# A change to a kernel

A Trainium2 kernel in Tile. Each change is traced through the code before it is run; then its result is given, and at the end why.

## The inputs

From the reference program:

~~~python
kernel_name = 'mk_gnn_ffn_d1_gnn_r16_15f1ed'
~~~

The reference program's inputs, by name, type and shape:

~~~text
x: float32 [3125, 256]
src: int32 [50000]
dst: int32 [50000]
L0_gnn_W: float32 [256, 2048]
L0_gnn_att_src: float32 [8, 256]
L0_gnn_att_dst: float32 [8, 256]
L0_gnn_bias: float32 [256]
L0_ffn_router_w: float32 [8, 256]
L0_ffn_w1: float32 [8, 256, 256]
L0_ffn_b1: float32 [8, 256]
L0_ffn_w2: float32 [8, 256, 256]
L0_ffn_b2: float32 [8, 256]
~~~

## The kernel

This version passes the check below. Parts that the changes do not touch are left out, as marked.

~~~python
from contextlib import ExitStack
import concourse.bass as bass
import concourse.tile as tile
from concourse import mybir
from concourse._compat import with_exitstack
F32 = mybir.dt.float32
BF16 = mybir.dt.bfloat16
I32 = mybir.dt.int32
U32 = mybir.dt.uint32
AF = mybir.ActivationFunctionType
ALU = mybir.AluOpType
AX = mybir.AxisListType
PSUM = bass.MemoryType.PSUM
DRAM = bass.MemoryType.DRAM
P = 128
N = 3125
C = 256
# ... lines 18 to 20 left out
NT = 25
NP = NT * P
LAST = N - (NT - 1) * P
R = 100
# ... lines 25 to 31 left out
EXP = 8
EPS = 1e-5
BIG = 1e30
PARTS = ((0, 8), (8, 18), (18, NT))
PE_HEADS = 3
COMB = -(-NT // 4)
FIRST = 21
EVEN = 96
XG = ((0, 5), (5, 10), (10, 15), (15, 20), (20, NT))
XE = 3
RG = ((0, 7), (7, 13), (13, 19), (19, 23), (23, NT))
SUP = 25
CPS = K // SUP
HALF = CPS // 2
Q = 4
SEQ = tuple(range(1, SUP)) + (0,)
QW = 32
REAL = -(-E // P)
CX = C + H
IC = 20
SLOT = IC + 2
CROSS = SUP * P
NONE = CROSS + K
NRES = 3712
# ... lines 56 to 61 stand in the diff
def general_gnn(ctx, tc, xs, key, W, att_src, att_dst, bias_b, res, res_row, cst):
    nc = tc.nc
    V, S, G, T = nc.vector, nc.scalar, nc.gpsimd, nc.tensor
    ident, below, prev_m, next_m, ones, col, col_b, row, eps = cst
    dram = ctx.enter_context(tc.tile_pool(name="gdram", bufs=1, space=DRAM))
    h_tab = dram.tile([NP, F], F32, name="h_tab")
    part = dram.tile([EP + 1, C], F32, name="part")
    as_tab = dram.tile([NP, H], F32, name="as_tab")
    ad_first = dram.tile([EP + NP, H], F32, name="ad_first")
    edge = ctx.enter_context(tc.tile_pool(name="g_edge", bufs=1))
# ... lines 72 to 77 left out
    srcT = edge.tile([P, J * R], I32, name="srcT")
    fT = edge.tile([P, J * R], F32, name="fT")
    carry = edge.tile([P, J * R], F32, name="carry")
    first_row = edge.tile([P, NT], I32, name="first_row")
    part_row = edge.tile([P, NT], I32, name="part_row")
# ... lines 83 to 86 left out
    wk = ph1.enter_context(tc.tile_pool(name="g_wk", bufs=1))
    wk2 = ph1.enter_context(tc.tile_pool(name="g_wk2", bufs=1))
    ps1 = ph1.enter_context(tc.tile_pool(name="g_ps1", bufs=1, space=PSUM))
    def split(shift, mask, name):
        i = wk.tile([R, L], I32, name="field_i")
        f = wk.tile([R, L], F32, name=name)
        V.tensor_scalar(i, key, shift, mask, op0=ALU.logical_shift_right, op1=ALU.bitwise_and)
        V.tensor_copy(f, i)
        return f
    def to_chunks(t, dest):
        p = ps1.tile([P, J, R], F32, name="tp", bufs=2)
        for j in range(J):
            T.transpose(p[:, j, :], t[:, j * P:(j + 1) * P], ident[:R, :R])
# ... lines 100 to 106 left out
    for i, att in enumerate((att_src, att_dst)):
        attb = wk2.tile([P, F], F32, name="attb")
        nc.sync.dma_start(attb, bass.AP(tensor=att.tensor, offset=att.offset, ap=[[0, P], [1, F]]))
        for kc in range(2):
            tmp = wk2.tile([P, F], F32, name="wtmp")
            V.tensor_mul(tmp, W_sb[:, kc, :], attb)
            V.tensor_reduce(vatt[:, kc, i * H:(i + 1) * H], tmp.rearrange("p (h c) -> p h c", h=H),
                            axis=AX.X, op=ALU.add)
# ... lines 115 to 117 left out
    rs = wk.tile([P, NT], F32, name="ln_rs")
    for t in range(NT):
        V.bn_stats(st[:, t, :], xs[:, t, :])
        V.bn_aggr(mv[:, t, :], st[:, t, :])
    S.activation(rs, mv[:, :, 1], AF.Sqrt, bias=eps)
    V.reciprocal(rs, rs)
    pa = ps1.tile([P, NT, 2 * H], F32, name="pa")
    for t in range(NT):
        xn = wk2.tile([P, C], F32, name="xn", bufs=3)
        V.tensor_scalar(xn, xs[:, t, :], mv[:, t, 0:1], rs[:, t:t + 1], op0=ALU.subtract, op1=ALU.mult)
        p = ps1.tile([P, 2, P], F32, name="tp", bufs=2)
        for kc in range(2):
            T.transpose(p[:, kc, :], xn[:, kc * P:(kc + 1) * P], ident)
        S.copy(xnT[:, :, t * P:(t + 1) * P], p)
# ... lines 132 to 135 left out
    for c in range(J * R):
        G.indirect_dma_start(out=al_src[:, c, :], out_offset=None, in_=as_tab,
                             in_offset=bass.IndirectOffsetOnAxis(ap=srcT[:, c:c + 1], axis=0))
# ... lines 139 to 153 left out
    V.tensor_scalar(dd, dd, 1.0, None, op0=ALU.add)
# ... lines 155 to 161 left out
    V.tensor_scalar(pen_f, nf, 1.0, BIG, op0=ALU.subtract, op1=ALU.mult)
    whole = wk.tile([R, 2], F32, name="whole")
# ... lines 164 to 169 left out
    V.tensor_scalar(pen_row, nf_row, 1.0, BIG, op0=ALU.subtract, op1=ALU.mult)
    at = wk.tile([R, L], F32, name="at")
    at_i = wk.tile([R, L], I32, name="field_i")
    G.iota(at_i, pattern=[[1, L]], base=0, channel_multiplier=0)
# ... lines 174 to 179 left out
    V.tensor_tensor_scan(first, begin, begin, initial=0.0, op0=ALU.max, op1=ALU.max)
# ... lines 181 to 189 left out
    V.scalar_tensor_tensor(cpos, cpos, 1.0, nf0, op0=ALU.add, op1=ALU.mult)
    V.tensor_scalar(cpos, cpos, 1.0, None, op0=ALU.subtract)
    pc = ps1.tile([P, J, R], F32, name="tp", bufs=2)
# ... lines 193 to 222 left out
    has = wk.tile([P, NT], F32, name="has")
    V.tensor_scalar(has, count, 0.0, None, op0=ALU.is_gt)
    node_i = wk.tile([P, NT], I32, name="node_i")
    G.iota(node_i, pattern=[[P, NT]], base=EP, channel_multiplier=1)
# ... lines 227 to 236 left out
    V.tensor_scalar(end_i, t1, 1.0, 0.0, op0=ALU.subtract, op1=ALU.max)
    V.tensor_scalar(end_i, end_i, 7, 7, op0=ALU.logical_shift_right, op1=ALU.logical_shift_left)
# ... lines 239 to 241 left out
    V.scalar_tensor_tensor(part_row, none, float(EP), t1, op0=ALU.mult, op1=ALU.add)
# ... lines 243 to 247 left out
    for t in range(NT):
        ins = G.indirect_dma_start(out=ad_first, out_offset=bass.IndirectOffsetOnAxis(ap=first_row[:, t:t + 1], axis=0),
                                   in_=asad[:, t, H:], in_offset=None)
        tc.declare_no_dep(ins.ins, group="ad", reason="every node has a row of its own")
        tc.add_to_no_dep_group("ad", ins.ins)
    ph1.close()
    with tc.tile_pool(name="g_soft", bufs=1) as sp, tc.tile_pool(name="g_soft2", bufs=2) as sp2, \
            tc.tile_pool(name="g_psL", bufs=2, space=PSUM) as psL:
# ... lines 256 to 260 left out
        def run_scan(dest, val, d0, row0, op0, op1, initial, back=False):
# ... lines 262 to 264 left out
            ends = sp2.tile([R, H], F32, name="ends")
# ... lines 266 to 309 left out
    with tc.tile_pool(name="g_msg", bufs=3) as mp, tc.tile_pool(name="g_psM", bufs=6, space=PSUM) as psM:
        pk = None
        VH = H - PE_HEADS
        for k in range(K):
            c = (k % J) * R + k // J
            hg = mp.tile([P, F], F32, name="hg", bufs=6)
            G.indirect_dma_start(out=hg, out_offset=None, in_=h_tab,
                                 in_offset=bass.IndirectOffsetOnAxis(ap=srcT[:, c:c + 1], axis=0))
# ... lines 318 to 334 left out
        for t in range(NT):
            g = mp.tile([P, C], F32, name="gn")
            G.indirect_dma_start(out=g, out_offset=None, in_=part,
                                 in_offset=bass.IndirectOffsetOnAxis(ap=part_row[:, t:t + 1], axis=0))
            V.tensor_add(g, g, bias_b)
            nc.sync.dma_start(res[t * P:(t + 1) * P, :], g)
        G.iota(res_row, pattern=[[P, NT]], base=0, channel_multiplier=1)
@with_exitstack
def gnn_ffn_kernel(ctx: ExitStack, tc: tile.TileContext, x, src, dst, W, att_src, att_dst, bias,
                   router_w, w1, b1, w2, b2, out):
    nc = tc.nc
    V, S, G, T = nc.vector, nc.scalar, nc.gpsimd, nc.tensor
    const = ctx.enter_context(tc.tile_pool(name="const", bufs=1))
    keep = ctx.enter_context(tc.tile_pool(name="keep", bufs=1))
    dram = ctx.enter_context(tc.tile_pool(name="dram", bufs=1, space=DRAM))
    xn_tab = dram.tile([NP, CX], F32, name="xn_tab")
    ad_tab = dram.tile([NP + QW, H], F32, name="ad_tab")
    res = dram.tile([NRES, C], F32, name="res")
# ... lines 353 to 360 left out
    xin = x_in.enter_context(tc.tile_pool(name="xin", bufs=1, side="right"))
    late = ctx.enter_context(tc.tile_pool(name="late", bufs=1))
# ... lines 363 to 385 left out
    nc.sync.dma_start(bias_b, bass.AP(tensor=bias.tensor, offset=bias.offset, ap=[[0, P], [1, C]]))
    xs = xin.tile([P, NT, C], F32, name="xs")
# ... lines 388 to 397 left out
    G.iota(diff, pattern=[[1, P]], base=0, channel_multiplier=-1)
    ident = const.tile([P, P], F32, name="ident")
    V.tensor_scalar(ident, diff, 0.0, None, op0=ALU.is_equal)
    below = const.tile([P, P], F32, name="below")
    V.tensor_scalar(below, diff, 0.0, None, op0=ALU.is_gt)
    prev_m = const.tile([P, P], F32, name="prev_m")
    V.tensor_scalar(prev_m, diff, 1.0, None, op0=ALU.is_equal)
    next_m = const.tile([P, P], F32, name="next_m")
    V.tensor_scalar(next_m, diff, -1.0, None, op0=ALU.is_equal)
    corner = const.tile([P, P], F32, name="corner")
    V.tensor_scalar(corner, diff, float(P - 1), None, op0=ALU.is_equal)
    ones = const.tile([P, P], F32, name="ones")
    V.memset(ones, 1.0)
    col_i = const.tile([P, P], I32, name="col_i")
    G.iota(col_i, pattern=[[1, P]], base=0, channel_multiplier=0)
# ... lines 413 to 416 left out
    row_i = const.tile([P, 1], I32, name="row_i")
    G.iota(row_i, pattern=[[0, 1]], base=0, channel_multiplier=1)
    row = const.tile([P, 1], F32, name="row")
    V.tensor_copy(row, row_i)
    is_node = const.tile([P, 1], F32, name="is_node")
    V.tensor_scalar(is_node, row, float(LAST), None, op0=ALU.is_lt)
    eps = const.tile([P, 1], F32, name="eps")
    V.memset(eps, EPS)
    G.memset(xs[:, NT - 1, :], 0.0)
    ddf = ein.tile([R, L], F32, name="ddf")
    V.tensor_copy(ddf, dcur)
    before = psA.tile([R, 1], F32, name="before")
# ... lines 429 to 433 left out
    V.tensor_reduce(violr, viol, axis=AX.X, op=ALU.add)
    pv = psA.tile([1, 1], F32, name="pv")
    T.matmul(pv, violr, ones[:R, 0:1], start=True, stop=True)
    flag = ein.tile([1, 1], I32, name="flag")
    V.tensor_scalar(flag, pv, 0.0, None, op0=ALU.is_gt)
    V.scalar_tensor_tensor(key, dcur, 4096.0, scur, op0=ALU.mult, op1=ALU.add)
    early.close()
    unsorted = nc.values_load(flag[0:1, 0:1], min_val=0, max_val=1)
    with tc.If(unsorted > 0):
        with tc.tile_pool(name="srt", bufs=1) as srt, tc.tile_pool(name="srt2", bufs=2) as srt2, \
                tc.tile_pool(name="srtp", bufs=1, space=PSUM) as srtp, \
                tc.tile_pool(name="srtd", bufs=1, space=DRAM) as srtd:
            digit_i = srt.tile([R, L], I32, name="digit_i")
# ... lines 447 to 450 left out
            pos_i = srt.tile([R, L], I32, name="pos_i")
            cnt = srt.tile([R, 64], F32, name="cnt")
            tot = srt.tile([R, 64], F32, name="tot")
            base = srt.tile([R, 64], F32, name="base")
            for n_pass, (shift, mask) in enumerate(((12, 63), (18, 63))):
                buf = srtd.tile([EP, 1], I32, name=f"sorted{n_pass}")
                V.tensor_scalar(digit_i, key, shift, mask, op0=ALU.logical_shift_right, op1=ALU.bitwise_and)
                V.tensor_copy(digit, digit_i)
                for b in range(64):
                    oh = srt2.tile([R, L], F32, name="oh")
                    V.tensor_scalar(oh, digit, float(b), None, op0=ALU.is_equal)
                    V.tensor_reduce(cnt[:, b:b + 1], oh, axis=AX.X, op=ALU.add)
# ... lines 463 to 466 left out
                V.tensor_tensor_scan(base, zero[:, :64], tot, initial=-1.0, op0=ALU.add, op1=ALU.add)
                V.tensor_sub(base, base, tot)
                V.tensor_add(base, base, pb[:, 0, :])
                V.memset(pos, 0.0)
                for b in range(64):
                    oh = srt2.tile([R, L], F32, name="oh")
                    cs = srt2.tile([R, L], F32, name="cs")
                    V.tensor_scalar(oh, digit, float(b), None, op0=ALU.is_equal)
                    V.tensor_tensor_scan(cs, zero, oh, initial=base[:, b:b + 1], op0=ALU.add, op1=ALU.add)
                    V.tensor_mul(cs, cs, oh)
                    V.tensor_add(pos, pos, cs)
                V.tensor_copy(pos_i, pos)
                for t in range(L):
                    ins = G.indirect_dma_start(
                        out=buf, out_offset=bass.IndirectOffsetOnAxis(ap=pos_i[:, t:t + 1], axis=0),
                        in_=key[:, t:t + 1], in_offset=None)
                    tc.declare_no_dep(ins.ins, group=f"sort{n_pass}", reason="every edge has a place of its own")
                    tc.add_to_no_dep_group(f"sort{n_pass}", ins.ins)
                nc.sync.dma_start(key, buf.rearrange("(r l) o -> r (l o)", l=L))
    edge_in.close()
# ... lines 487 to 495 stand in the diff
        nc.sync.dma_start(b1_sb, b1)
# ... lines 497 to 503 stand in the diff
    chain_b = chain_p[:, :2 * K].rearrange("p (k s) -> p k s", s=2)
    pen_p = edge.tile([H, 2 * K + 1], F32, name="pen_p")
    thru_b = edge.tile([P, K], F32, name="thru_b")
    base_b = edge.tile([P, K], F32, name="base_b")
    last_b = edge.tile([P, K], F32, name="last_b")
    off_s = edge.tile([1, K], I32, name="off_s")
    node = edge.tile([P, NT], F32, name="node")
    k0f = edge.tile([P, NT], F32, name="k0f")
    k0_i = edge.tile([P, NT], I32, name="k0_i")
# ... lines 513 to 520 left out
    wk = ph1.enter_context(tc.tile_pool(name="wk", reuse_waits="tile", bufs=1))
    wk2 = ph1.enter_context(tc.tile_pool(name="wk2", reuse_waits="tile", bufs=2))
    wx = ph1.enter_context(tc.tile_pool(name="wx", reuse_waits="tile", bufs=1))
    wx2 = ph1.enter_context(tc.tile_pool(name="wx2", reuse_waits="tile", bufs=2))
    ps1 = ph1.enter_context(tc.tile_pool(name="ps1", reuse_waits="tile", bufs=1, space=PSUM))
# ... lines 526 to 529 left out
    def split(shift, mask, plus, name):
        i = wk.tile([R, L], I32, name="field_i", bufs=2)
        f = wk.tile([R, L], F32, name=name)
        V.tensor_scalar(i, key, shift, mask, op0=ALU.logical_shift_right, op1=ALU.bitwise_and)
# ... lines 534 to 541 left out
    def to_chunks(t, dest):
        p = ps1.tile([P, J, R], F32, name="tc")
        for j in range(J):
            T.transpose(p[:, j, :], t[:, j * P:(j + 1) * P], ident[:R, :R])
        nat = wk2.tile([P, R, J], F32, name="nat")
        S.copy(nat, p.rearrange("p j r -> p r j"))
        nat = nat.rearrange("p r j -> p (r j)").rearrange("p (z b i) -> p z b i", z=2, i=HALF)
        for z, d in enumerate(in_groups(dest)):
# ... lines 550 to 552 left out
    rs = wk.tile([P, NT], F32, name="ln_rs")
# ... lines 554 to 557 left out
    def stats_of(a, b):
        for t in range(a, b):
            V.bn_stats(st[:, t, :], xs[:, t, :])
            V.bn_aggr(mv[:, t, :], st[:, t, :])
    def root(a, b):
        S.activation(rs[:, a:b], mv[:, a:b, 1], AF.Sqrt, bias=eps)
    def normed(a, b, engine=G):
        V.reciprocal(rs[:, a:b], rs[:, a:b])
        for t in range(a, b):
            engine.tensor_scalar(xn[:, t, :C], xs[:, t, :], mv[:, t, 0:1], rs[:, t:t + 1], op0=ALU.subtract, op1=ALU.mult)
    xT, wT = [], {}
    def turned(a, b):
        for t in range(a, b):
            p = ps1.tile([P, 2, P], F32, name="tp", bufs=2)
            for kc in range(2):
                T.transpose(p[:, kc, :], xs[:, t, kc * P:(kc + 1) * P], ident)
            xT.append(wx.tile([P, 2, P], F32, name=f"xT{t}"))
            S.copy(xT[t], p)
    def turn_w(h):
        wT[h] = wx2.tile([P, 2, 2, P], F32, name="wT")
        p = ps1.tile([P, 2, 2, P], F32, name="wp", bufs=2)
        for half in range(2):
            for kc in range(2):
                o = h * C + half * P
                T.transpose(p[:, half, kc, :], W_sb[:, kc, o:o + P], ident)
        S.copy(wT[h], p)
    def att_times_w(h):
        for half in range(2):
            T.matmul(pv, att_h[:, half, h, :], wT[h][:, half].rearrange("p k c -> p (k c)"),
                     start=(h + half == 0), stop=((h, half) == (H - 1, 1)))
    for a, b in XG[XE:]:
        load_x(a, b, nc.sync)
    flg = wk.tile([R, J, 4, P], F32, name="flg")
    goes = wk.tile([R, L], F32, name="goes")
    G.memset(flg[:, :, 0, 0:1], 0.0)
    G.memset(flg[:, :, 1, P - 1:P], 0.0)
# ... lines 594 to 599 stand in the diff
    head_i = edge.tile([R, J], I32, name="head_i")
    nf = wk.tile([R, L], F32, name="nf")
    pt = ps1.tile([P, 2, 2 * H], F32, name="pm")
    for half in range(2):
        T.transpose(pt[:, half, :], att[:, half * P:(half + 1) * P], ident[:2 * H, :2 * H])
    turned(*XG[0])
    V.memset(att_h, 0.0)
    for i in range(2):
        V.tensor_copy(att_h.rearrange("p a h x -> p a (h x)")[:, :, i * H:i * H + (H - 1) * (2 * H + 1) + 1:2 * H + 1],
                      pt[:, :, i * H:(i + 1) * H])
# ... lines 610 to 614 left out
    def runs():
# ... lines 616 to 618 left out
        V.tensor_tensor(nf[:, 1:], dd[:, 1:], dd[:, :L - 1], op=ALU.is_equal)
        V.tensor_tensor(nf[:, 0:1], dd[:, 0:1], pn[:R, 0:1], op=ALU.is_equal)
        V.tensor_tensor(head[:, 2, J - 1:J], dd[:, L - 1:L], pn[:R, 1:2], op=ALU.is_equal)
        V.tensor_scalar(head_i, by_chunk(dd)[:, :, 0], 1.0, float(H), op0=ALU.subtract, op1=ALU.mult)
    def flags():
        S.copy(flg[:, :, 0, 1:], by_chunk(nf)[:, :, 1:])
        S.copy(flg[:, :, 1, :P - 1], by_chunk(nf)[:, :, 1:])
# ... lines 626 to 632 left out
    def from_first():
        V.tensor_tensor(by_chunk(drel), by_chunk(dd), by_chunk(dd)[:, :, 0:1].to_broadcast([R, J, P]), op=ALU.subtract)
# ... lines 635 to 645 left out
        V.tensor_tensor_scan(rank, goes, fresh, initial=0.0, op0=ALU.mult, op1=ALU.add)
# ... lines 647 to 653 left out
    def labels():
        thru4 = wk.tile([R, J], F32, name="thru4")
        V.scalar_tensor_tensor(thru4, nr[:, :, 0], 1.0, cin[:, :, 0], op0=ALU.is_equal, op1=ALU.mult)
# ... lines 657 to 659 left out
        V.scalar_tensor_tensor(by_chunk(is_a), by_chunk(rank), 1.0, cin.to_broadcast([R, J, P]),
                               op0=ALU.is_equal, op1=ALU.mult)
        is_b = wk.tile([R, L], F32, name="is_b")
        V.tensor_tensor(by_chunk(is_b), by_chunk(rank), nr.to_broadcast([R, J, P]), op=ALU.is_equal)
        V.tensor_mul(by_chunk(is_b), by_chunk(is_b), thru4[:, :, None].to_broadcast([R, J, P]))
        V.scalar_tensor_tensor(by_chunk(lab), by_chunk(rank), 1.0, cin.to_broadcast([R, J, P]),
                               op0=ALU.subtract, op1=ALU.subtract)
        V.scalar_tensor_tensor(is_a, is_a, float(IC + 1), lab, op0=ALU.mult, op1=ALU.add)
        V.tensor_scalar(lab, lab, -1.0, float(IC + 1), op0=ALU.mult, op1=ALU.add)
        V.tensor_mul(lab, lab, is_b)
        V.tensor_add(lab, lab, is_a)
    def constants():
        V.tensor_copy(kcol, kcol_i)
        tgt_i = wk.tile([P, 1], I32, name="tgt_i")
        V.tensor_scalar(tgt_i, row_i, 5, None, op0=ALU.logical_shift_right)
        tgt = wk.tile([P, 1], F32, name="tgt")
        V.tensor_copy(tgt, tgt_i)
        V.scalar_tensor_tensor(slot_m, tgt, float(-QW), row, op0=ALU.mult, op1=ALU.add)
        for g in range(4):
            V.tensor_scalar(mask[:, g], col[:, :CPS, None].to_broadcast([P, CPS, H]), float(J * g), tgt,
# ... lines 680 to 683 left out
    G.iota(kcol_i, pattern=[[1, K]], base=0, channel_multiplier=0)
    G.iota(node_i, pattern=[[P, NT]], base=1, channel_multiplier=1)
# ... lines 686 to 723 left out
    V.tensor_reduce(mean, pv, axis=AX.X, op=ALU.add)
    V.tensor_scalar(mean, mean, 1.0 / C, None, op0=ALU.mult)
    V.tensor_scalar(v16, pv, mean, None, op0=ALU.subtract)
    pt = ps1.tile([P, 2, 2 * H], F32, name="pm")
# ... lines 728 to 747 left out
    thru, inner, begun, off, over = (fresh_row(n) for n in ("thru", "inner", "begun", "off", "over"))
    V.scalar_tensor_tensor(thru, nr, 1.0, cin, op0=ALU.is_equal, op1=ALU.mult)
# ... lines 750 to 758 left out
    V.tensor_tensor_scan(off, carry7, inner, initial=0.0, op0=ALU.mult, op1=ALU.add)
    lows = off[:, :K // 2].rearrange("o (b i) -> o b i", i=HALF)[:, ::-1, HALF - 1:HALF]
    highs = off[:, K // 2:].rearrange("o (b i) -> o b i", i=HALF)
    V.tensor_tensor(highs, highs, lows.to_broadcast([1, SUP, HALF]), op=ALU.add)
    V.tensor_scalar(over, off, float(P), None, op0=ALU.is_gt)
    V.scalar_tensor_tensor(over, inner, float(IC), over, op0=ALU.is_gt, op1=ALU.add)
    V.scalar_tensor_tensor(over, dlast, float(QW - 1), over, op0=ALU.is_gt, op1=ALU.add)
    badf = fresh_row("badf", 1)
    V.tensor_reduce(badf, over, axis=AX.X, op=ALU.add)
    V.tensor_scalar(bad_i, badf, 0.0, None, op0=ALU.is_gt)
    V.tensor_sub(off, off, inner)
    V.tensor_scalar(off, off, float(P), None, op0=ALU.min)
# ... lines 771 to 794 left out
    with tc.tile_pool(name="msg1", reuse_waits="tile", bufs=1) as m1:
        msg = ctx.enter_context(ExitStack())
        mp = msg.enter_context(tc.tile_pool(name="msg", reuse_waits="tile", bufs=2))
# ... lines 798 to 803 left out
        pm = psM.enter_context(tc.tile_pool(name="psM", reuse_waits="tile", bufs=1, space=PSUM))
# ... lines 805 to 808 left out
        def fetch(b):
            g = []
            for i in range(CPS):
                if in_use(b, i // HALF):
                    if i % Q == 0:
                        g.append(mp.tile([P, Q, CX], F32, name="g", bufs=10))
                    c = b * CPS + i
                    G.indirect_dma_start(out=g[-1][:, i % Q, :], out_offset=None, in_=xn_tab,
                                         in_offset=bass.IndirectOffsetOnAxis(ap=srcS[:, c:c + 1], axis=0))
# ... lines 818 to 841 left out
        def logits(g, oh, bd):
# ... lines 843 to 848 left out
            pt = pm.tile([n_t, P], F32, name="pt")
# ... lines 850 to 902 left out
        def rows_out(pw, row0, engine=None, n=P):
# ... lines 904 to 923 left out
        def chunk_rows():
            for t in range(NT):
                if t % 8 == 0:
                    rows.append(scrap()[:, :8 * P].rearrange("p (t q) -> p t q", q=P)[:, :min(8, NT - t), :])
                G.indirect_dma_start(out=rows[-1][:, t % 8, :], out_offset=None, in_=dd_d,
                                     in_offset=bass.IndirectOffsetOnAxis(ap=k0_i[:, t:t + 1], axis=0))
# ... lines 930 to 935 left out
            p8 = pm.tile([H, 4, SUP * 4], F32, name=("pt", "pa")[i0 // 4 % 2])
# ... lines 937 to 953 left out
        def weight_sum(m8, l8p, a8, b8):
# ... lines 955 to 957 left out
            ends = by_slot(a8)[:, :, 0]
# ... lines 959 to 969 left out
        for j in range(J):
            G.indirect_dma_start(out=adw[:, j, :], out_offset=None, in_=nodes8,
                                 in_offset=bass.IndirectOffsetOnAxis(ap=head_i[:, j:j + 1], axis=0))
# ... lines 973 to 1047 left out
        pm = psT.enter_context(tc.tile_pool(name="psT", reuse_waits="tile", bufs=1, space=PSUM))
# ... lines 1049 to 1060 left out
        with tc.tile_pool(name="tail", reuse_waits="tile", bufs=1) as tp:
            def node_rows():
# ... lines 1063 to 1069 left out
                has = tp.tile([P, NT], F32, name="has")
# ... lines 1071 to 1082 left out
                total = tp.tile([P, NT], F32, name="total")
                V.tensor_copy(total, pr[:, 2, :])
                nth = tp.tile([P, NT], F32, name="nth")
# ... lines 1086 to 1089 left out
                V.scalar_tensor_tensor(k1, k1, float(CROSS), nth, op0=ALU.add, op1=ALU.subtract)
                V.tensor_mul(k1, k1, cross)
                V.tensor_add(nth, nth, k1)
                V.tensor_scalar(nth, nth, float(NONE), None, op0=ALU.subtract)
                V.tensor_mul(nth, nth, has)
                V.tensor_scalar(res_row, nth, float(NONE), None, op0=ALU.add)
# ... lines 1096 to 1098 left out
            def weighted(kc, h):
                V.tensor_tensor(flat(kc, h), flat(kc, h), pcs[h][:, :, :K], op=ALU.mult)
                zk = zb[:, kc, h]
                G.tensor_add(zk[:, 1:, 0], zk[:, 1:, 0], zk[:, :K - 1, 1])
# ... lines 1103 to 1108 left out
            ws, steps = {}, node_rows()
            for h in range(2, H):
                ws[h] = tp.tile([P, 2, K], F32, name=f"w{h}")
                nc.sync.dma_start(ws[h].rearrange("p z a -> p (z a)"),
                                  bass.AP(tensor=part_w.tensor, offset=part_w[h:h + 1, :].offset, ap=[[0, P], [1, 2 * K]]))
            xs2 = ctx.enter_context(tc.tile_pool(name="xs2", reuse_waits="tile", bufs=1, side="right"))
            xs = xs2.tile([P, NT, C], F32, name="xs")
            for a, b in ((0, 6), (6, 12), (12, 18), (18, NT - 1)):
                nc.sync.dma_start(xs[:, a:b, :], rows_of(x, a, b))
            G.memset(xs[:, NT - 1, :], 0.0)
            for p0, p1 in ((0, LAST // 16 * 16), (LAST // 16 * 16, LAST)):
                nc.sync.dma_start(xs[p0:p1, NT - 1, :], x[(NT - 1) * P + p0:(NT - 1) * P + p1, :])
# ... lines 1121 to 1127 left out
            for i in range(CPS):
                if i == 6:
                    next(steps)
                    weighted(0, 0)
                if i == 12:
                    next(steps)
                    weighted(1, 0)
                times_w(zs[(SUP - 1) % 2], i, pw[1], True)
            rows_out(pw[1], SEQ[-1] * P, S)
            next(steps)
# ... lines 1138 to 1140 left out
            todo = [(kc, h) for h in range(H) for kc in range(2)]
            for n, (kc, h) in enumerate(todo):
                if kc == 0 and h >= 2:
                    pcs.append(pm.tile([P, 2, 512], F32, name="pc", bufs=2))
                    S.copy(pcs[h][:, :, :K], ws[h])
                if n >= 2:
                    weighted(kc, h)
                if n:
                    joined(*todo[n - 1])
            joined(*todo[-1])
            for m in range(J):
                rows_out(pw[m], CROSS + m * R, (S, V)[m % 2], R)
            psT.close()
        first.close()
    fast.close()
    bad = nc.values_load(bad_i[0:1, 0:1], min_val=0, max_val=1)
    with tc.If(bad > 0):
        general_gnn(tc, xs, key, W, att_src, att_dst, bias_b, res, res_row,
                    (ident, below, prev_m, next_m, ones, col, col_b, row, eps))
    fin = ctx.enter_context(tc.tile_pool(name="fin", reuse_waits="tile", bufs=1))
    fin2 = ctx.enter_context(tc.tile_pool(name="fin2", reuse_waits="tile", bufs=2))
# ... lines 1162 to 1171 stand in the diff
    G.memset(comb, 0.0)
    rwT = fin.tile([P, 2, EXP], F32, name="rwT")
    pt = psF.tile([P, 2, EXP], F32, name="tp")
    for kc in range(2):
        T.transpose(pt[:, kc, :], rw_in[:, kc * P:(kc + 1) * P], ident[:EXP, :EXP])
    V.tensor_copy(rwT, pt)
    def keep_warm(n):
# ... lines 1179 to 1184 stand in the diff
    V.tensor_scalar(below_m, below, 1.0, None, op0=ALU.subtract)
    st = fin.tile([P, NT, 6], F32, name="ln_st")
    mv = fin.tile([P, NT, 2], F32, name="ln_mv")
    rs = fin.tile([P, NT], F32, name="ln_rs")
    c0 = fin.tile([P, NT], F32, name="c0")
    c1 = fin.tile([P, NT], F32, name="c1")
    place = [fin.tile([P, NT], I32, name=f"place{i}") for i in range(2)]
    gate = [fin.tile([P, NT], F32, name=f"gate{i}") for i in range(2)]
    prs = [psF.tile([P, C], F32, name=name, bufs=n)[:, :(b - a) * EXP].rearrange("p (t e) -> p t e", e=EXP)
           for (a, b), (name, n) in zip(PARTS, (("py", 2), ("py", 2), ("pr", 1)))]
    goes_on = []
    for i, (a, b) in enumerate(PARTS):
        goes_on.append(fin.tile([P, EXP, b - a], F32, name=f"goes_on{i}"))
        V.memset(goes_on[i], 1.0)
# ... lines 1199 to 1205 stand in the diff
        S.activation(rs[:, a:b], mv[:, a:b, 1], AF.Sqrt, bias=eps)
    def scale(a, b):
        V.reciprocal(rs[:, a:b], rs[:, a:b])
        V.scalar_tensor_tensor(c0[:, a:b], mv[:, a:b, 0], -1.0, rs[:, a:b], op0=ALU.mult, op1=ALU.mult)
    turned, copied = [], []
    def router():
        if copied:
            t, tokT = copied.pop()
            i = next(i for i, (a, b) in enumerate(PARTS) if a <= t < b)
            for kc in range(2):
                T.matmul(prs[i][:, t - PARTS[i][0], :], tokT[:, kc, :], rwT[:, kc, :], start=(kc == 0), stop=(kc == 1))
    def copy_out():
        if turned:
            t, p = turned.pop()
            tokT = fin2.tile([P, 2, P], F32, name="tokT", bufs=3)
            S.copy(tokT, p)
            router()
# ... lines 1223 to 1229 stand in the diff
            copy_out()
            turned.append((t, p))
        if any(b == e for _, e in PARTS):
            copy_out()
            router()
    def with_input(t):
        S.activation(xs[:, t, :], xs[:, t, :], AF.Identity, bias=c0[:, t:t + 1], scale=c1[:, t:t + 1])
    class Route:
        def __init__(self, i):
            self.i, (self.a, self.b) = i, PARTS[i]
            self.n, self.nt = self.b - self.a, expert_tiles(self.a, self.b)
            self.wide = [P, self.n, EXP]
            self.red, self.prob, self.tmp = self.new("red", [P, self.n]), self.new("prob"), self.new("tmp")
        def new(self, name, shape=None, dt=F32):
            return fin.tile(shape or self.wide, dt, name=f"{name}{self.i}")
        def spread(self, v):
            return v[:, :, None].to_broadcast(self.wide)
        def exps(self):
            p = prs[self.i]
            V.tensor_reduce(self.red, p, axis=AX.X, op=ALU.max)
            V.tensor_tensor(self.prob, p, self.spread(self.red), op=ALU.subtract)
            S.activation(self.prob, self.prob, AF.Exp)
        def places(self):
            a, b, n, red, prob, tmp, spread, new = self.a, self.b, self.n, self.red, self.prob, self.tmp, self.spread, self.new
            V.tensor_reduce(red, prob, axis=AX.X, op=ALU.add)
# ... lines 1255 to 1262 left out
            for q in range(2):
                v = left if q else prob
                V.tensor_reduce(big[q], v, axis=AX.X, op=ALU.max)
# ... lines 1266 to 1268 left out
                V.tensor_tensor(is_big, is_big, desc[:, None, :].to_broadcast(self.wide), op=ALU.mult)
                yield
                V.tensor_reduce(red, is_big, axis=AX.X, op=ALU.max)
                yield
                V.tensor_tensor(oh[q], is_big, spread(red), op=ALU.is_equal)
# ... lines 1274 to 1281 left out
            pq = psF.tile([P, 2, n * EXP], F32, name="pq", bufs=1)
# ... lines 1283 to 1287 left out
            tot, cum, size, ends = new("tot", [P, EXP, n]), new("cum", [P, EXP, n]), new("size", [P, EXP]), new("ends", [P, EXP])
            self.ends = ends
            size_i = new("size_i", [P, EXP], I32)
# ... lines 1291 to 1295 left out
            V.tensor_scalar(size_i, cum[:, :, n - 1], float(P - 1), None, op0=ALU.add)
# ... lines 1297 to 1299 left out
            V.tensor_tensor_scan(ends, ones[:, :EXP], size, initial=0.0, op0=ALU.mult, op1=ALU.add)
            yield
            V.tensor_sub(size, ends, size)
            at = new("at")
            V.tensor_add(at, cum.rearrange("p e t -> p t e"), pq[:, 0, :].rearrange("p (t e) -> p t e", e=EXP))
            yield
            V.scalar_tensor_tensor(at, size[:, None, :].to_broadcast(self.wide), float(P), at, op0=ALU.mult, op1=ALU.add)
            yield
            rowf = new("rowf", [P, n])
            for q in range(2):
                V.tensor_mul(tmp, at, oh[q])
# ... lines 1311 to 1316 stand in the diff
                for q in range(2):
                    ins = G.indirect_dma_start(
                        out=xd[self.i], out_offset=bass.IndirectOffsetOnAxis(ap=place[q][:m, t:t + 1], axis=0),
                        in_=tok_all[:m, t, :], in_offset=None)
                    tc.declare_no_dep(ins.ins, group=f"xd{self.i}", reason="every token has a row of its own")
                    tc.add_to_no_dep_group(f"xd{self.i}", ins.ins)
            yield
        def owners(self):
            nt, new = self.nt, self.new
            own, sel = new("own", [P, nt]), new("sel", [P, nt])
            self.own_i = new("own_i", [P, nt], I32)
            V.memset(own, 0.0)
            for e in range(EXP - 1):
                V.scalar_tensor_tensor(own, col[:, :nt], self.ends[:, e:e + 1], own, op0=ALU.is_ge, op1=ALU.add)
                yield
            V.tensor_copy(self.own_i, own)
            yield
            V.tensor_scalar(sel, own, row, None, op0=ALU.is_equal)
            pb = psF.tile([P, 2, nt], F32, name="pq", bufs=1)
            for f in range(2):
                T.matmul(pb[:, f, :], b1_sb[:, f * P:(f + 1) * P], sel[:EXP, :], start=True, stop=True)
            yield "bias"
# ... lines 1339 to 1342 left out
        def gates(self):
# ... lines 1344 to 1349 left out
            for q in range(2):
                V.tensor_mul(gate[q][:, a:b], self.big[q], red)
                d = tmp if q else comb[:, a:b, :EXP]
                yield
                V.tensor_mul(d, self.oh[q], self.spread(gate[q][:, a:b]))
                yield
            V.tensor_add(comb[:, a:b, :EXP], comb[:, a:b, :EXP], tmp)
            yield
    def at_once(steps, to=""):
        for x in steps:
            if x == to:
                break
    routes = [Route(i) for i in range(len(PARTS))]
    S.activation(rs[:, 0:1], eps, AF.Sqrt)
# ... lines 1364 to 1366 left out
    scale(0, 2)
# ... lines 1368 to 1371 left out
    scale(2, 5)
# ... lines 1373 to 1377 left out
    scale(5, 8)
# ... lines 1379 to 1382 left out
    scale(8, 11)
    routes[0].exps()
    tokens(8, 11)
    steps = routes[0].places()
    at_once(steps, "counts")
    add_stats(12, 13)
    at_once(steps)
# ... lines 1390 to 1393 left out
    scale(11, 14)
# ... lines 1395 to 1398 left out
    at_once(owners, "bias")
    scale(14, 18)
# ... lines 1401 to 1406 left out
    scale(18, NT)
    tokens(18, 21)
    steps = routes[1].places()
    at_once(steps, "counts")
    tokens(21, NT)
    at_once(steps)
    routes[2].exps()
    V.tensor_scalar(c1, rs, 1.0, None, op0=ALU.add)
    keep_warm(8)
    def later():
        yield from routes[1].owners()
        yield from routes[2].places()
        yield from routes[0].gates()
        yield from routes[2].owners()
        yield from routes[1].gates()
        yield from routes[2].gates()
    tiles = [(i, j) for i, (a, b) in enumerate(PARTS) for j in range(expert_tiles(a, b))]
    ends = [sum(expert_tiles(a, b) for a, b in PARTS[:i + 1]) for i in range(len(PARTS))]
    n_load, xt, xT, w1_t, w2_t, gT, regs = 4, {}, {}, {}, {}, {}, {}
# ... lines 1426 to 1432 stand in the diff
        if j % 8 == 0:
            nt = expert_tiles(*PARTS[i])
            _, regs[engine] = nc.values_load_multi_w_load_instructions(
                routes[i].own_i[0:1, j:min(j + 8, nt)], engines=[engine], min_val=0, max_val=EXP - 1,
                skip_runtime_bounds_check_because="a count of at most seven comparisons")
        return regs[engine][j % 8]
    def turn(n):
        if n < len(tiles):
            w1_t[n] = fin2.tile([P, 1, 2 * C], F32, name="w1_t", bufs=3)
            V.tensor_copy(w1_t[n], wa[:, bass.ds(expert_of(n, DVE_), 1), :])
            w2_t[n] = fin2.tile([P, 1, 2 * C], F32, name="w2_t", bufs=4)
            S.copy(w2_t[n], wb[:, bass.ds(expert_of(n, ACT_), 1), :])
            pt = psF.tile([P, 2, P], F32, name="tp")
            for kc in range(2):
                T.transpose(pt[:, kc, :], xt[n][:, kc * P:(kc + 1) * P], ident)
            xT[n] = fin2.tile([P, 2, P], F32, name="xT", bufs=3)
            V.tensor_copy(xT[n], pt)
    def up(n):
        if n < len(tiles):
            i, j = tiles[n]
            ph = psF.tile([P, 2, P], F32, name="ph")
            for f in range(2):
                for kc in range(2):
                    T.matmul(ph[:, f, :], w1_t[n][:, 0, kc * C + f * P:kc * C + (f + 1) * P], xT[n][:, kc, :],
                             start=(kc == 0), stop=(kc == 1))
            gT[n] = fin2.tile([P, 2, P], F32, name="gT", bufs=3)
            for f in range(2):
                S.activation(gT[n][:, f, :], ph[:, f, :], AF.Gelu, bias=routes[i].bias_t[:, f, j:j + 1])
    def down(n):
        if n >= 0:
            i, j = tiles[n]
# ... lines 1464 to 1483 stand in the diff
        T.matmul(pb, cT[t // 4][s, :], b2_sb[s, :], start=True, stop=True)
        V.tensor_add(xs[:, t, :], xs[:, t, :], pb)
    def store(t):
        m = rows_at(t)
        m0 = m // 16 * 16
        nc.sync.dma_start(out[t * P:t * P + m0, :], xs[:m0, t, :])
# ... lines 1490 to 1496 stand in the diff
    for n in range(len(tiles) + 1):
        load(n + n_load)
        turn(n + 1)
        up(n)
# ... lines 1501 to 1507 stand in the diff
        if n % 2 and inputs:
# ... lines 1509 to 1538 stand in the diff
def kernel(**inputs):
    import numpy as _np
    import concourse.bacc as _bacc
    import concourse.tile as _tile
    from concourse import mybir as _mybir
    from concourse.bass_utils import run_bass_kernel_spmd as _run
    nc = _bacc.Bacc("TRN2", target_bir_lowering=False, num_devices=1)
    arrays, args = {}, []
    for name in _INS:
        a = _np.ascontiguousarray(inputs[name])
        arrays[f"in_{name}_dram"] = a
        args.append(nc.dram_tensor(f"in_{name}_dram", a.shape, _mybir.dt.from_np(a.dtype), kind="ExternalInput").ap())
    for i, (shape, dtype) in enumerate(_OUTS):
        dt = _mybir.dt.from_np(_np.dtype(dtype))
        args.append(nc.dram_tensor(f"out_{i}_dram", shape, dt, kind="ExternalOutput").ap())
# ... lines 1554 to 1558 left out
~~~

## The check

Each version is built for the chip and then run in the instruction-level simulator with its race detector on. The run must end, and the outputs must be finite and agree with the reference within bounds. A version can fail by a data race, a semaphore race, a deadlock, NaN or inf, wrong values, a read of memory that it has not written, or a refusal by the build. The simulator fills memory that was never written with NaN and refuses most reads of bytes that still belong to an earlier tile. Tile gives a tile its slot at its first write; tiles of one tag take their slots in the order in which the code first writes them, while other ready work may be reordered; a deadlock over slots is found when the kernel is built.

## Change 1, to the kernel above

~~~diff
--- before.py
+++ after.py
@@ -56,6 +56,9 @@
 def expert_tiles(a, b):
     pairs = 2 * (min(b * P, N) - a * P)
     return (pairs + EXP * (P - 1)) // P
+CY = C + 2
+MOST = max(b - a for a, b in PARTS)
+ROWS = expert_tiles(0, MOST) * P
 def rows_of(ap, n0, n1):
     return ap[n0 * P:n1 * P, :].rearrange("(t p) c -> p t c", p=P)
 @with_exitstack
@@ -487,9 +490,9 @@
     b2_sb = late.tile([P, C], F32, name="b2_sb")
     b1_sb = late.tile([EXP, C], F32, name="b1_sb")
     rw_in = late.tile([EXP, C], F32, name="rw_in")
-    zrow = late.tile([P, C], F32, name="zrow")
-    xd = [dram.tile([expert_tiles(a, b) * P, C], F32, name=f"xd{i}") for i, (a, b) in enumerate(PARTS)]
-    yd = [dram.tile([expert_tiles(a, b) * P, C], F32, name=f"yd{i}") for i, (a, b) in enumerate(PARTS)]
+    zrow = late.tile([P, CY], F32, name="zrow")
+    xd = [dram.tile([expert_tiles(a, b) * P, CY], F32, name=f"xd{i}") for i, (a, b) in enumerate(PARTS)]
+    yd = [dram.tile([ROWS + 2 * MOST * P, C], F32, name=f"yd{i}") for i in range(len(PARTS))]
     def load_late():
         for x in range(4):
             nc.sync.dma_start(b2_sb[32 * x:32 * x + EXP, :], b2)
@@ -497,7 +500,7 @@
         nc.sync.dma_start(rw_in, router_w)
         for i, (a, b) in enumerate(PARTS):
             nc.sync.dma_start(xd[i].rearrange("(t p) c -> p t c", p=P),
-                              zrow[:, None, :].to_broadcast([P, expert_tiles(a, b), C]))
+                              zrow[:, None, :].to_broadcast([P, expert_tiles(a, b), CY]))
     srcS = edge.tile([P, K], I32, name="srcS")
     labS = edge.tile([P, K], F32, name="labS")
     chain_p = edge.tile([P, 2 * K + 1], F32, name="chain_p")
@@ -594,6 +597,7 @@
     G.memset(goes, 1.0)
     G.memset(by_chunk(goes)[:, :, 0:1], 0.0)
     G.memset(zrow, 0.0)
+    G.memset(zrow[:, C:], -1.0)
     nc.sync.dma_start(res[NONE:, :], bias_b[:NRES - NONE, :])
     nc.sync.dma_start(ad_tab[NP:, :].rearrange("(o a) h -> o (a h)", o=1), zrow[0:1, :QW * H])
     head = wk.tile([R, 5, J], F32, name="head")
@@ -1162,10 +1166,10 @@
     psF = ctx.enter_context(tc.tile_pool(name="psF", reuse_waits="tile", bufs=2, space=PSUM))
     PE_, DVE_, ACT_, SP_ = (getattr(mybir.EngineType, x) for x in ("PE", "DVE", "Activation", "SP"))
     ctx.enter_context(tc.manual_schedule(engines={PE_, DVE_, ACT_, SP_}))
-    tok_all = fin.tile([P, NT, C], F32, name="tok_all")
+    tok_all = fin.tile([P, NT, CY], F32, name="tok_all")
     def fetch_rows(a, b):
         for t in range(a, b):
-            G.indirect_dma_start(out=tok_all[:, t, :], out_offset=None, in_=res,
+            G.indirect_dma_start(out=tok_all[:, t, :C], out_offset=None, in_=res,
                                  in_offset=bass.IndirectOffsetOnAxis(ap=res_row[:, t:t + 1], axis=0))
     fetch_rows(0, FIRST)
     comb = fin.tile([P, 4 * COMB, 32], F32, name="comb")
@@ -1179,6 +1183,14 @@
         warm = psF.tile([P, C], F32, name="ph")
         for _ in range(n):
             T.matmul(warm, ident, bias_b, start=True, stop=True)
+    own_row = fin.tile([P, 32], F32, name="own_row")
+    own_row_i = fin.tile([P, 32], I32, name="own_row_i")
+    G.iota(own_row_i, pattern=[[P, 32]], base=0, channel_multiplier=1)
+    to_i = fin.tile([P, NT, 1], I32, name="to_i")
+    for a, b in PARTS:
+        G.iota(to_i[:, a:b, 0], pattern=[[2 * P, b - a]], base=ROWS, channel_multiplier=2)
+    V.tensor_copy(own_row, own_row_i)
+    V.tensor_copy(tok_all[:, :, C + 1:], to_i)
     desc = fin.tile([P, EXP], F32, name="desc")
     V.tensor_scalar(desc, col[:, :EXP], -1.0, float(EXP), op0=ALU.mult, op1=ALU.add)
     below_m = fin.tile([P, P], F32, name="below_m")
@@ -1199,7 +1211,7 @@
         V.memset(goes_on[i][:, :, 0:1], 0.0)
     def add_stats(a, b):
         for t in range(a, b):
-            V.tensor_add(xs[:, t, :], xs[:, t, :], tok_all[:, t, :])
+            V.tensor_add(xs[:, t, :], xs[:, t, :], tok_all[:, t, :C])
             V.bn_stats(st[:, t, :], xs[:, t, :])
             V.bn_aggr(mv[:, t, :], st[:, t, :])
     def root(a, b):
@@ -1223,7 +1235,7 @@
             copied.append((t, tokT))
     def tokens(a, b):
         for t in range(a, b):
-            S.activation(tok_all[:, t, :], xs[:, t, :], AF.Identity, bias=c0[:, t:t + 1], scale=rs[:, t:t + 1])
+            S.activation(tok_all[:, t, :C], xs[:, t, :], AF.Identity, bias=c0[:, t:t + 1], scale=rs[:, t:t + 1])
             p = psF.tile([P, 2, P], F32, name="tp")
             for kc in range(2):
                 T.transpose(p[:, kc, :], tok_all[:, t, kc * P:(kc + 1) * P], ident)
@@ -1311,6 +1323,8 @@
                 yield
                 V.tensor_reduce(rowf, tmp, axis=AX.X, op=ALU.add)
                 yield
+                if not q:
+                    V.tensor_copy(tok_all[:, a:b, C:C + 1], rowf[:, :, None])
                 V.tensor_copy(place[q][:, a:b], rowf)
             for t in range(a, b):
                 m = P if t < NT - 1 else LAST
@@ -1426,7 +1440,7 @@
     def load(n):
         if n < len(tiles):
             i, j = tiles[n]
-            xt[n] = fin2.tile([P, C], F32, name="xt", bufs=n_load + 2)
+            xt[n] = fin2.tile([P, CY], F32, name="xt", bufs=n_load + 3)
             nc.sync.dma_start(xt[n], xd[i][j * P:(j + 1) * P, :])
     def expert_of(n, engine):
         i, j = tiles[n]
@@ -1464,20 +1478,34 @@
             py = psF.tile([P, C], F32, name="py")
             for f in range(2):
                 T.matmul(py, gT[n][:, f, :], w2_t[n][:, 0, f * C:(f + 1) * C], start=(f == 0), stop=(f == 1))
-            ys = fin2.tile([P, C], F32, name="ys", bufs=4)
+            to_f = fin2.tile([P, 1], F32, name="to_f")
+            to = fin2.tile([P, 1], I32, name="to", bufs=16)
+            V.scalar_tensor_tensor(to_f, xt[n][:, C:C + 1], own_row[:, j:j + 1], xt[n][:, C + 1:], op0=ALU.is_equal, op1=ALU.add)
+            V.tensor_max(to, to_f, own_row[:, j:j + 1])
+            ys = fin2.tile([P, C], F32, name="ys", bufs=12)
             V.tensor_copy(ys, py)
-            nc.sync.dma_start(yd[i][j * P:(j + 1) * P, :], ys)
+            ins = G.indirect_dma_start(out=yd[i], out_offset=bass.IndirectOffsetOnAxis(ap=to[:, 0:1], axis=0),
+                                       in_=ys, in_offset=None)
+            tc.declare_no_dep(ins.ins, group=f"yd{i}", reason="every token has a row of its own for each of its experts")
+            tc.add_to_no_dep_group(f"yd{i}", ins.ins)
     def rows_at(t):
         return P if t < NT - 1 else LAST
-    def fetch_y(i, t, q):
+    def load_y(i, t):
+        m, o = rows_at(t), ROWS + 2 * (t - PARTS[i][0]) * P
+        y = fin2.tile([P, 2, C], F32, name="y", bufs=4)
+        for m0, m1 in ((0, m // 16 * 16), (m // 16 * 16, m)):
+            if m0 < m1:
+                nc.sync.dma_start(y[m0:m1], yd[i][o + 2 * m0:o + 2 * m1, :].rearrange("(p s) c -> p s c", s=2))
+        return t, y
+    def add_y(t, y, q):
         m = rows_at(t)
-        y = fin2.tile([P, C], F32, name="y", bufs=8)
-        G.indirect_dma_start(out=y[:m], out_offset=None, in_=yd[i],
-                             in_offset=bass.IndirectOffsetOnAxis(ap=place[q][:m, t:t + 1], axis=0))
-        return t, q, y
-    def add_y(t, q, y):
-        m = rows_at(t)
-        V.scalar_tensor_tensor(xs[:m, t, :], y[:m], gate[q][:m, t:t + 1], xs[:m, t, :], op0=ALU.mult, op1=ALU.add)
+        V.scalar_tensor_tensor(xs[:m, t, :], y[:m, 1 - q, :], gate[q][:m, t:t + 1], xs[:m, t, :], op0=ALU.mult, op1=ALU.add)
+    cT = {}
+    def turn_comb(x):
+        pt = psF.tile([P, P], F32, name="tp")
+        T.transpose(pt, comb[:, 4 * x:4 * x + 4, :].rearrange("p t e -> p (t e)"), ident)
+        cT[x] = fin.tile([P, P], F32, name=f"cT{x}")
+        S.copy(cT[x], pt)
     def second_bias(t):
         pb = psF.tile([P, C], F32, name=("py", "ph")[t % 2])
         s = slice(32 * (t % 4), 32 * (t % 4) + EXP)
@@ -1490,7 +1518,7 @@
         if m0 < m:
             nc.sync.dma_start(out[t * P + m0:t * P + m, :], xs[m0:m, t, :])
     steps = later()
-    todo, fetched = {}, []
+    todo, fetched = [], []
     for n in range(n_load):
         load(n)
     turn(0)
@@ -1501,7 +1529,7 @@
         down(n - 1)
         i = tiles[min(n, len(tiles) - 1)][0]
         if n in ends[:-1]:
-            todo = [(i - 1, t, q) for t in range(*PARTS[i - 1]) for q in range(2)]
+            todo += [(i - 1, t) for t in range(*PARTS[i - 1])]
             assert not inputs
         if n == 0 or n in ends[:-1]:
             inputs = list(range(*PARTS[i]))
@@ -1509,30 +1537,38 @@
             with_input(inputs.pop(0))
         for _ in range(2):
             next(steps, None)
-        if i and n > ends[i - 1] + 1:
-            while todo and len(fetched) < 8:
-                fetched.append(fetch_y(*todo.pop(0)))
-            if n > ends[i - 1] + 4 and fetched:
-                add_y(*fetched.pop(0))
-    assert next(steps, 0) == 0 and not todo
-    while fetched:
-        add_y(*fetched.pop(0))
-    cT = []
+        if i and n > ends[i - 1] + 5:
+            if todo and len(fetched) < 3:
+                fetched.append(load_y(*todo.pop(0)))
+            if n > ends[i - 1] + 8 and fetched:
+                t, y = fetched.pop(0)
+                for q in range(2):
+                    add_y(t, y, q)
+    assert next(steps, 0) == 0
+    while todo or fetched:
+        if todo:
+            fetched.append(load_y(*todo.pop(0)))
+        if len(fetched) > 2 or not todo:
+            t, y = fetched.pop(0)
+            for q in range(2):
+                add_y(t, y, q)
     for x in range(COMB):
-        pt = psF.tile([P, P], F32, name="tp")
-        T.transpose(pt, comb[:, 4 * x:4 * x + 4, :].rearrange("p t e -> p (t e)"), ident)
-        cT.append(fin.tile([P, P], F32, name=f"cT{x}"))
-        S.copy(cT[x], pt)
+        turn_comb(x)
     a, b = PARTS[-1]
+    last = [NT - 1, *range(a, NT - 1)]
+    for t in last:
+        second_bias(t)
     for t in range(a):
         second_bias(t)
         store(t)
-    for t in (NT - 1, *range(a, NT - 1)):
-        y = [fetch_y(len(PARTS) - 1, t, q) for q in range(2)]
-        second_bias(t)
-        for v in y:
-            add_y(*v)
+    fetched = [load_y(len(PARTS) - 1, t) for t in last[:4]]
+    for x, t in enumerate(last):
+        y = fetched[x][1]
+        for q in range(2):
+            add_y(t, y, q)
         store(t)
+        if x + 4 < len(last):
+            fetched.append(load_y(len(PARTS) - 1, last[x + 4]))
 _INS = ['x', 'src', 'dst', 'L0_gnn_W', 'L0_gnn_att_src', 'L0_gnn_att_dst', 'L0_gnn_bias', 'L0_ffn_router_w',
         'L0_ffn_w1', 'L0_ffn_b1', 'L0_ffn_w2', 'L0_ffn_b2']
 _OUTS = [((N, C), 'float32')]
~~~

### Trace

1. Hunks in order.
 - Constants `CY`, `MOST`, `ROWS`.
 - `zrow` and `xd` widen to CY; `yd` becomes `[ROWS + 2 * MOST * P, C]`. The `xd` fill broadcasts CY columns.
 - `zrow[:, C:]` is set to -1.
 - `tok_all` widens; `fetch_rows`, `add_stats` and `tokens` use `:C`.
 - New `own_row`, `own_row_i`, `to_i`; column C+1 of `tok_all` is written.
 - `places` writes column C.
 - `xt` is CY wide with 7 slots.
 - `down` computes `to` and scatters `ys` (12 slots) into `yd[i]` from the Pool queue, in a no-dep group.
 - `fetch_y` becomes `load_y` on SP, with `y` [P,2,C] in 4 slots.
 - `add_y`, `turn_comb`, the `todo` logic and the tail are reordered.

2. Constants. `PARTS` has lengths 8, 10, 7, so MOST = 10. `expert_tiles(0, 10)` = (2560 + 1016) // 128 = 27, so ROWS = 3456. The parts have (2048+1016)//128 = 23, 27, and (2·821+1016)//128 = 20 tiles. So `ends` = [23, 50, 70], and `yd` has 3456 + 2560 = 6016 rows. The largest j is 26, inside the 32 columns of `own_row`.

3. `zrow`. Does anything see -1 where 0 was wanted? `ad_tab` takes `zrow[0:1, :QW * H]`. That slice fitted the old 256-column tile, so it ends at or before C and stays zero. Could the `xd` fill precede the -1? The call of `load_late` is in left-out lines. The two memsets are adjacent, so a call that follows the zeroing in program order also follows the -1. Padding rows therefore hold 256 zeros and two -1 values, which leaves the expert input finite.

4. `tok_all`. The indirect gather writes `:C` from `res`, whose rows are C wide: counts match. `tokens` writes `:C`, and the transposes read `kc * P:(kc + 1) * P`, below 256. The scatter reads `tok_all[:m, t, :]`, 258 elements, into `xd` rows of 258. Who writes columns 256 and 257? Column 257 comes from `V.tensor_copy(tok_all[:, :, C + 1:], to_i)`, [P,25,1] to [P,25,1]. Three iotas over `PARTS` cover all of `to_i`. Column 256 comes from `tok_all[:, a:b, C:C + 1]` with `rowf[:, :, None]` at q = 0, before the scatters in code. Each scatter names that row as its operand, so it waits for both.

5. `rowf` at q = 0 is the same value that becomes `place[0]`, the row in `xd[i]`. Tile j of that buffer puts row j·128+p on partition p. `own_row_i` has pattern `[[P, 32]]` and channel step 1, hence 128j + p. The equality is between exact small integers in fp32. `rowf` is reused for q = 1 only after the copy, on the same manually ordered engine.

6. `to` by hand. Token p of tile t has base 3456 + 256(t-a) + 2p. A q = 0 copy: equal, so base + 1. A q = 1 copy has a different `xd` row, so base + 0. `add_y` reads `y[:m, 1 - q, :]`: index 1 for q = 0 and index 0 for q = 1, with `gate[q]`. These agree. Padding: (-1 == own) + -1 = -1, and the max gives own = 128j + p ≤ 26·128+127 = 3455, under ROWS. A real token's value is at least 3456, so the max keeps it. The largest is 3456 + 2304 + 254 + 1 = 6015, the last row.

7. Legality. `scalar_tensor_tensor` has two [P,1] SBUF inputs and an [P,1] fp32 scalar, all starting at partition 0, so the differing-quadrant hazard of the Trainium skill's VectorE page cannot arise. `tensor_max` writes I32 from fp32 integers, which are exact below 2^24. The Pool scatter moves SBUF to DRAM with no PSUM operand. The DMA page requires unique indices within one indirect scatter; step 6 gives 128 distinct ones.

8. Is the no-dep declaration true? Different tiles of part i write different tokens' slots, or different own rows. Each (token, q) occurs once in `xd[i]`. So no two scatters of a group share a row, and none needs an order.

9. Do loads follow all scatters? `down(n - 1)` precedes the `n in ends[:-1]` test. At n = 23, tile 22, the last of part 0, has been scattered in code. The first `load_y` comes at n = 29. Part 1: n = 56, after tile 49. The last part is loaded after the loop, where n = 70 ran `down(69)`. The group removes scatter-to-scatter edges; a plain read of `yd[i]` is outside it, as the `xt` load is outside the `xd` group.

10. Unwritten rows? For t = 24, m = LAST = 53: pieces of 48 and 5 partitions read rows o to o+96 and o+96 to o+106. Each of the 53 tokens has two scattered rows, so all 106 are written. Full tiles give one piece of 256 rows, the second being skipped by `if m0 < m1`. `add_y` reads only `[:m]`.

11. Slots. At trip n, `load(n + 4)` takes an `xt` slot of 7; its predecessor is tile n-3, last read by `down(n - 3)` at trip n-2. Trip 69 loads nothing. `y`: at most three are fetched in the loop. The drain appends to three, then pops to two. The tail starts with four, and the fifth load comes in code after the first tile's two adds. `ys` at tile 12 waits for scatter 0, whose inputs are earlier DVE work. SP waiting at `load_y` needs scatters of a finished part, whose inputs were loaded earlier on SP, and from the fifth load on a `y` slot that adds earlier in code free. No cycle is visible. `to` with 16 and `to_f` with 2 follow the same order.

12. Does work on `xs` stay ordered? `with_input` for part 0 pops on odd n: 11 pops for 8 tiles; part 1: 14 for 10; part 2: 10 for 7. Adds for part 0 start at n = 32, later than before, and gate steps run two a trip, so the gates are earlier in code. The bias of the last part now precedes its adds, each tile still gets bias, two adds and then `store`. All `cT` entries exist before any `second_bias`. The PSUM tags `py`, `ph`, `tp` keep shapes and slot counts.

13. Leftovers. Parts 0 and 1 load during later trips: 29 to 49 has 21 trips for 8 tiles, 56 to 70 has 15 for 10, and the `while` drains what remains before the stores. `todo +=` loses nothing.

14. Space. `ys` adds 8 KiB; `xt` about 1.3 KiB; `to`, `to_f`, `own_row`, `to_i` and `tok_all` about 1 KiB. `y` is unchanged at 8 KiB. That is near 10.5 KiB per partition. The total cannot be formed because the declarations of several late tiles are left out. The largest printed, `xs` and `tok_all`, are about 25 KiB each against about 208 KiB usable.

15. Weighing. No fault was followed to a failure. The riskiest access is the unordered scatter into `yd[i]`, closed by the ROWS split plus `2 * P` and channel step 2, which give every row one writer. Residual doubt lies in unseen space and the builder's handling of the new DVE form. The forecast is a pass.

Verdict before the run: it passes the check (chance of passing: 81 in 100).

### Result

The version passed the check.

## Why change 1 passed

A near version failed with a data race:

~~~text
RaceCondition: Single-core race (core 0)
WRITE(yd0_4454) without proper synchronization with prior op WRITE(yd0_4454) that updates DMASW5_49 to 4720, but this WRITE only waited on DMASW5_49 >= 4704. Both are SDMA packets (numbered per (queue, engine) ring, over the whole run, in the order their producers registered them): prior is packets on SWDGE queue 0 (qPoolDynamic) engines 12,13,14,15 (#483 on engine 0); current is packets on SWDGE queue 0 (qPoolDynamic) engines 0,1,2,3,4,5,6,7,8,9,10,11,12,13,14,15 (#486 on engine 0): the two DMAs spray these bytes over their engines differently (or the simulator does not know which engine move [cut]
[cut]
~~~

From that version to this one (the hunks that bear on the fault; one other is left out):

~~~diff
--- before.py
+++ after.py
@@ -48,6 +48,4 @@
 QW = 32
 REAL = -(-E // P)
-CY = C + 2
-MOST = max(b - a for a, b in PARTS) * P
 CX = C + H
 IC = 20
@@ -59,4 +57,7 @@
     pairs = 2 * (min(b * P, N) - a * P)
     return (pairs + EXP * (P - 1)) // P
+CY = C + 2
+MOST = max(b - a for a, b in PARTS)
+ROWS = expert_tiles(0, MOST) * P
 def rows_of(ap, n0, n1):
     return ap[n0 * P:n1 * P, :].rearrange("(t p) c -> p t c", p=P)
@@ -492,5 +493,5 @@
     zrow = late.tile([P, CY], F32, name="zrow")
     xd = [dram.tile([expert_tiles(a, b) * P, CY], F32, name=f"xd{i}") for i, (a, b) in enumerate(PARTS)]
-    yd = [dram.tile([2 * MOST + 2, C], F32, name=f"yd{i}") for i in range(len(PARTS))]
+    yd = [dram.tile([ROWS + 2 * MOST * P, C], F32, name=f"yd{i}") for i in range(len(PARTS))]
     def load_late():
         for x in range(4):
@@ -597,6 +598,5 @@
     G.memset(by_chunk(goes)[:, :, 0:1], 0.0)
     G.memset(zrow, 0.0)
-    G.memset(zrow[:, C:C + 1], -1.0)
-    G.memset(zrow[:, C + 1:], float(2 * MOST))
+    G.memset(zrow[:, C:], -1.0)
     nc.sync.dma_start(res[NONE:, :], bias_b[:NRES - NONE, :])
     nc.sync.dma_start(ad_tab[NP:, :].rearrange("(o a) h -> o (a h)", o=1), zrow[0:1, :QW * H])
@@ -1187,9 +1187,9 @@
     own_row_i = fin.tile([P, 32], I32, name="own_row_i")
     G.iota(own_row_i, pattern=[[P, 32]], base=0, channel_multiplier=1)
-    twice_i = fin.tile([P, NT, 1], I32, name="twice_i")
+    to_i = fin.tile([P, NT, 1], I32, name="to_i")
     for a, b in PARTS:
-        G.iota(twice_i[:, a:b, 0], pattern=[[2 * P, b - a]], base=0, channel_multiplier=2)
+        G.iota(to_i[:, a:b, 0], pattern=[[2 * P, b - a]], base=ROWS, channel_multiplier=2)
     V.tensor_copy(own_row, own_row_i)
-    V.tensor_copy(tok_all[:, :, C + 1:], twice_i)
+    V.tensor_copy(tok_all[:, :, C + 1:], to_i)
     desc = fin.tile([P, EXP], F32, name="desc")
     V.tensor_scalar(desc, col[:, :EXP], -1.0, float(EXP), op0=ALU.mult, op1=ALU.add)
@@ -1479,6 +1479,8 @@
             for f in range(2):
                 T.matmul(py, gT[n][:, f, :], w2_t[n][:, 0, f * C:(f + 1) * C], start=(f == 0), stop=(f == 1))
+            to_f = fin2.tile([P, 1], F32, name="to_f")
             to = fin2.tile([P, 1], I32, name="to", bufs=16)
-            V.scalar_tensor_tensor(to, xt[n][:, C:C + 1], own_row[:, j:j + 1], xt[n][:, C + 1:], op0=ALU.is_equal, op1=ALU.add)
+            V.scalar_tensor_tensor(to_f, xt[n][:, C:C + 1], own_row[:, j:j + 1], xt[n][:, C + 1:], op0=ALU.is_equal, op1=ALU.add)
+            V.tensor_max(to, to_f, own_row[:, j:j + 1])
             ys = fin2.tile([P, C], F32, name="ys", bufs=12)
             V.tensor_copy(ys, py)
~~~

The riskiest access is the scatter into `yd[i]`, whose ordering the group `yd{i}` waives. It is sound only if no two scatters of a part name one row. Real tokens get `ROWS` + 256(t-a) + 2p + 0 or 1, at most 6015 of 6016 rows. Padding rows carry -1 twice from `G.memset(zrow[:, C:], -1.0)`, and `V.tensor_max(to, to_f, own_row[:, j:j + 1])` lifts them to their own 128j + p, at most 3455, below `ROWS` = 3456.

The near version set the last column to `float(2 * MOST)`, with its `MOST` = 1280. A padding row's -1 never equals `own_row`, so every one went to row 2560. Part 0 alone has 23·128 = 2944 rows for 2048 pairs, hence 896 padding rows sharing that row under the same no-dep claim. Its real rows ended at 2559 at most, each distinct. The message reports two unordered writes of `yd0_4454`, on engine sets that differ; the part printed gives no row, but by the counts above row 2560 is the only one that two scatters of part 0 both name.

The rule is the message's: a DMA write that overlaps an earlier DMA's write needs proper synchronization with it. The Trainium skill's DMA page agrees that nothing orders DMAs across engines, and asks for unique indices within one scatter. A chip was not run.

The trace in hindsight. The forecast was right. Step 8 decided it, on the row counts of step 6: no two scatters of a group share a row.

Step 11's "The drain appends to three, then pops to two" is false: part 1 loads at trips 56 to 58 and 60 to 66 and adds at 59 to 68, so `while todo or fetched` makes no trip.

Step 14's "`xt` about 1.3 KiB" is false: 7·1032 - 6·1024 = 1080 bytes, or 1248 with 32-byte padding.

Step 3 rested on the left-out call of `load_late`; step 14 on an unformed space total. The pass settles for the build and simulator the space, the `tensor_max` into I32, and the order of scatters before `load_y`.

To carry over. When scatters are declared independent, work out the row of every padding entry as well as every real one; a shared dump row makes the declaration false across DMAs and repeats an index within one.
